# A change to a kernel

A Trainium2 kernel in raw Bass. Each change is traced through the code before it is run; then its result is given, and at the end why.

## The inputs

From the reference program:

~~~python
kernel_name = 'mk_pixart_resid_d4_seqx_r8_c10e00'
~~~

The reference program's inputs, by name, type and shape:

~~~text
x: float32 [64, 64, 128]
ctx_1024: float32 [64, 64, 128]
condB_tau: float32 [64]
fside_BxS2_0: float32 [64, 64]
condB_pt: float32 [64]
_lenS2: int32 [64]
L0_xcond_Wq: float32 [128, 128]
L0_xcond_bq: float32 [128]
L0_xcond_Wk: float32 [128, 128]
L0_xcond_bk: float32 [128]
L0_xcond_Wv: float32 [128, 128]
L0_xcond_bv: float32 [128]
L0_xcond_Wo: float32 [128, 128]
L0_xcond_bo: float32 [128]
L0_ffn_g_info: float32 [12, 2, 128]
L0_ffn_W_qkv: float32 [128, 384]
L0_ffn_W_proj: float32 [128, 128]
L0_ffn_b_proj: float32 [128]
L1_xcond_Wq: float32 [128, 128]
L1_xcond_bq: float32 [128]
L1_xcond_Wk: float32 [128, 128]
L1_xcond_bk: float32 [128]
L1_xcond_Wv: float32 [128, 128]
L1_xcond_bv: float32 [128]
L1_xcond_Wo: float32 [128, 128]
L1_xcond_bo: float32 [128]
L1_ffn_Wg: float32 [128, 8]
L1_ffn_We: float32 [128, 128]
L1_ffn_be: float32 [128]
L2_xcond_W_a: float32 [128, 128]
L2_xcond_W_c: float32 [128, 256]
L2_ffn_gate_w: float32 [128, 8]
L2_ffn_sh_gate: float32 [128, 256]
L2_ffn_sh_up: float32 [128, 256]
L2_ffn_sh_down: float32 [256, 128]
L2_ffn_rt_gate: float32 [8, 128, 256]
L2_ffn_rt_up: float32 [8, 128, 256]
L2_ffn_rt_down: float32 [8, 256, 128]
L3_xcond_Wq: float32 [128, 128]
L3_xcond_bq: float32 [128]
L3_xcond_Wk: float32 [128, 128]
L3_xcond_bk: float32 [128]
L3_xcond_Wv: float32 [128, 128]
L3_xcond_bv: float32 [128]
L3_xcond_Wo: float32 [128, 128]
L3_xcond_bo: float32 [128]
L3_ffn_Wr: float32 [8, 128]
L3_ffn_br: float32 [8]
L3_ffn_W1: float32 [8, 512, 128]
L3_ffn_b1: float32 [8, 512]
L3_ffn_W2: float32 [8, 128, 512]
L3_ffn_b2: float32 [8, 128]
~~~

## The kernel

This version passes the check below. Parts that the changes do not touch are left out, as marked.

~~~python
from contextlib import ExitStack
import numpy as np
import concourse.bass as bass
from concourse import mybir
from concourse.alu_op_type import AluOpType as ALU
ACT = mybir.ActivationFunctionType
AX = mybir.AxisListType
F32 = mybir.dt.float32
BF16 = mybir.dt.bfloat16
I32 = mybir.dt.int32
U32 = mybir.dt.uint32
STOP_AFTER = 99
B, S, D = 64, 64, 128
H, E = 16, 8
G = H // 2
TOK = B * S
TILES = TOK // 128
CHUNK = 512
CHUNKS = TOK // CHUNK
TPC = CHUNK // 128
BPC = CHUNK // S
REG = 5
EPS = 1e-5
VW = E * 2 + 1
NE = 8
CAP = TOK // NE
# ... lines 27 to 33 stand in the diff
    fold = (p[:, None] % S == np.arange(S)[None, :]).astype(np.float32)
    is_reg = (np.arange(S) < REG)[None, :]
    cst = np.concatenate([
        np.eye(128), fold, fold * np.where(is_reg, 0.5, 1.0), np.zeros((128, 64)),
        head[:, None] % 2 == np.arange(2)[None, :], pair[:, None] % 2 == np.arange(2)[None, :],
        pair[:, None] == np.arange(G)[None, :],
        p[:, None] // S == pair[None, :] % 2, p[:, None] // S == np.arange(G)[None, :] % 2,
        np.zeros((128, 112)), head[:, None] == np.arange(H)[None, :], np.zeros((128, 112)),
        head[:, None] == p[None, :] % H, (p[:, None] // H == np.arange(CHUNKS)[None, :]) / H,
        np.repeat(NE - np.arange(NE), TILES)[None, :] + 0 * p[:, None],
        np.tile(np.arange(TILES) > 0, NE)[None, :] + 0 * p[:, None],
        p[:, None] <= p[None, :],
        np.arange(S)[None, :] + 0 * p[:, None], p[:, None] % S,
# ... lines 47 to 52 stand in the diff
    if not isinstance(value, int) or value > 0:
        eng.wait_ge(semaphore, value)
def pipeline(eng, count, period, lag, step):
    first = -(-max(lag + 1, period) // period)
    for k in range(first * period):
        step(k, k // period, k % period, lambda l, k=k: k - l >= 0)
    with eng.Fori(first, count // period) as turn:
        for u in range(period):
            step(turn * period + u, turn, u, lambda l: True)
    for k in range(count, count + lag):
        step(k, k // period, k % period, lambda l, k=k: k - l < count)
def build(nc, a, out):
    ctx = ExitStack()
    with ctx:
        def sb(name, shape, dt=F32):
            return ctx.enter_context(nc.sbuf_tensor(name, shape, dt))
        def pb(name):
            return ctx.enter_context(nc.psum_tensor(name, [128, 512], F32))
        def sem(name):
# ... lines 72 to 78 stand in the diff
        cst = sb("cst", [128, CST_COLS])
        ident = cst[:, 0:128]
        fold2 = cst[:, 128:192]
        fold_self = cst[:, 192:256]
        hp_mask = cst[:, 320:322]
        g2_mask = cst[:, 322:324]
        g_mask = cst[:, 324:332]
        v_mask = cst[:, 332:460]
        v_ones = cst[:, 460:468]
        heads_pad = cst[:, 468:708]
        heads_rep = cst[:, 708:836]
        mean_h = cst[:, 836:844]
        first_w = cst[:, 844:1100]
        not_first = cst[:, 1100:1356]
        upto = cst[:, 1356:1484]
        idx_row = cst[:, 1484:1548]
        idx_col = cst[:, 1548:1549]
        half_f = cst[0:2, 1549:1677]
# ... lines 97 to 102 stand in the diff
        ext = sb("ext", [CHUNKS, 6])
        clsb = sb("clsb", [CHUNKS, 3, CHUNK], BF16)
        neg_class = sb("neg_class", [2, H * REG], BF16)
        reg_den = [sb(f"reg_den{i}", [128, 2, 4]) for i in range(2)]
        reg_out = sb("reg_out", [128, B, REG])
# ... lines 108 to 113 left out
        xn = sb("xn", [128, TPC, D])
        xts = [sb(f"xts{i}", [128, CHUNK]) for i in range(2)]
# ... lines 116 to 119 left out
        rows_sb = sb("rows_sb", [65, TOK], BF16)
        addR = rows_sb[0:3, :]
        clsrow = rows_sb[32:33, :]
        maskR = sb("maskR", [3, TOK], BF16)
# ... lines 124 to 129 left out
        mx = [sb(f"mx{i}", [128, G]) for i in range(2)]
        Pr = [sb(f"Pr{i}", [128, 512]) for i in range(2)]
        Pt = [sb(f"Pt{i}", [128, 512]) for i in range(2)]
# ... lines 133 to 139 stand in the diff
        logit = sb("logit", [128, NE, TILES])
        oh = sb("oh", [128, NE, TILES])
        rt = sb("rt", [128, 4, NE, TILES])
# ... lines 143 to 154 left out
        sc2 = [sb(f"sc2{i}", [128, CHUNK]) for i in range(2)]
# ... lines 156 to 163 left out
        dest = sb("dest", [128, TILES], U32)
        ei = sb("ei", [128, 2, NE], I32)
        ef = sb("ef", [128, 3, NE])
        slots = sb("slots", [128, SLOTS, NE])
# ... lines 168 to 174 stand in the diff
        b1r = maskR[0:3, :]
# ... lines 176 to 183 stand in the diff
        psT = pb("psT")
        psY = pb("psY")
        x_loaded = sem("x_loaded")
# ... lines 187 to 232 left out
        slot_free = sem("slot_free")
# ... lines 234 to 266 left out
        zero_ready = sem("zero_ready")
        zeroed = sem("zeroed")
        xn_kept = sem("xn_kept")
        place_step = sem("place_step")
        score_act = sem("score_act")
# ... lines 272 to 278 stand in the diff
        sh_gate = sem("sh_gate")
        sh_up = sem("sh_up")
        sh_act = sem("sh_act")
# ... lines 282 to 284 left out
        e_turned = sem("e_turned")
        e_xT = sem("e_xT")
        e_hidden = sem("e_hidden")
        e_act = sem("e_act")
        e_h = sem("e_h")
        e_hturned = sem("e_hturned")
# ... lines 291 to 297 stand in the diff
        ones_again = sem("ones_again")
        routed_added = sem("routed_added")
        PLACE_STEPS = [0, 12, 24]
# ... lines 301 to 330 left out
        MOE = [(5, 256, SLOTS, 0), (7, 512, SLOTS, SLOTS)]
# ... lines 332 to 337 left out
        def _(sp):
            sp.dma_start(ctxT[:, 0:1024], a["ctxT"][:, 0:1024]).then_inc(ctx_first, 16)
            sp.dma_start(cst[:, :], a["cst"]).then_inc(cst_loaded, 16)
# ... lines 341 to 348 left out
            sp.dma_start(be[:, :], a["L1_ffn_be"].broadcast_to([128, D])).then_inc(w1f_loaded, 16)
# ... lines 350 to 352 left out
            for h in range(2):
                sp.dma_start(gcols[64 * h:64 * h + 64, 0, :], a["pt2"][h:h + 1, :].broadcast_to([64, TILES])).then_inc(l2_loaded, 16)
            sp.dma_start(rw[:, 0, :], a["L2_ffn_gate_w"]).then_inc(mw_loaded, 16)
# ... lines 356 to 363 stand in the diff
                sp.dma_start(addR[j:j + 1, :].rearrange("o (b k) -> o b k", b=B), dlb[:, j, :]).then_inc(rows_moved, 16)
            sp.wait_ge(rows_moved, 48)
            sp.dma_start(dl[:, 1, :], a["L3_ffn_b1"]).then_inc(b_loaded, 16)
# ... lines 367 to 372 left out
            if STOP_AFTER >= 5:
                sp.wait_ge(win_step, 7)
                sp.wait_ge(win_filled, 1)
                for j in range(2):
# ... lines 377 to 383 stand in the diff
                if m == 0:
                    sp.wait_ge(pv_ready, units_before[3])
                    w_in = wv[:, 0:(NE + 1) * 512]
# ... lines 387 to 408 left out
                                     a["L3_ffn_W2T"][e].rearrange("e (j p) d -> p e j d", p=128)).then_inc(experts_loaded, 16)
                sp.wait_ge(scattered, 16 * TILES * (m + 1))
# ... lines 411 to 423 stand in the diff
                mixture(1)
            final_x = min(STOP_AFTER, 8)
# ... lines 426 to 434 left out
        def _(pool):
            for i in range(2):
                pool.memset(on[i][:, :, :], 0.0).then_inc(consts_ready, 1)
# ... lines 438 to 444 stand in the diff
                             v_ones.unsqueeze(1).broadcast_to([128, B, G])).then_inc(consts_ready, 1)
            def attention(l):
                wb = units_before[l]
                def step(k, turn, u, live):
# ... lines 449 to 451 left out
                    pool.sem_inc(slot_free, 1)
                    pool.tensor_tensor(
                        kbd[s][:, :].rearrange("p (g k) -> p g k", g=G),
                        KT[:, bass.ds(at, S)].unsqueeze(1).broadcast_to([128, G, S]),
                        g_mask[:, :].unsqueeze(2).broadcast_to([128, G, S]), ALU.mult).then_inc(staged, 1)
                    pool.tensor_tensor(
                        qbd[s][:, :].rearrange("p (g k) -> p g k", g=2),
                        QT[:, bass.ds(at, S)].unsqueeze(1).broadcast_to([128, 2, S]),
                        hp_mask[:, :].unsqueeze(2).broadcast_to([128, 2, S]), ALU.mult).then_inc(staged, 1)
# ... lines 461 to 469 left out
                pipeline(pool, B, 4, 0, step)
# ... lines 471 to 475 left out
            def classes():
# ... lines 477 to 479 left out
                pool.memset(by_batch(clsb[:, 1, :])[:, :, 0:REG], 0.0).then_inc(sim_pool, 1)
                pool.wait_ge(sim_step, 6)
                pool.partition_all_reduce(ext[:, 2:4], ext[:, 0:2], CHUNKS, bass.bass_isa.ReduceOp.max).then_inc(sim_pool, 2)
            def registers():
                def step(k, turn, u, live):
                    s, r = u, (u + 1) % 2
                    if live(0):
                        wait_reuse(pool, reg_scores, k - 1)
                        pool.sem_inc(slot_free, 1)
                        pool.tensor_tensor(
                            kbd[s][:, 0:4 * H * REG].rearrange("p (b h q) -> p b h q", b=4, h=H),
                            QT[:, bass.ds(k * 4 * S, 4 * S)].rearrange("p (b s) -> p b s", b=4)[:, :, 0:REG]
                            .unsqueeze(2).broadcast_to([128, 4, H, REG]),
                            heads_pad[:, 112:128].unsqueeze(1).unsqueeze(3).broadcast_to([128, 4, H, REG]),
                            ALU.mult).then_inc(reg_staged, 1)
                    if live(1):
                        wait_reuse(pool, reg_turned, k - 2)
                        pool.wait_ge(reg_rden, k)
                        pool.sem_inc(slot_free, 1)
                        pool.tensor_tensor(
                            th[r][0:H * REG, :].rearrange("p (b j s) -> p b j s", b=4, j=2),
                            Pr[r][0:H * REG, 0:4 * S].rearrange("p (b s) -> p b s", b=4).unsqueeze(2)
                            .broadcast_to([H * REG, 4, 2, S]),
                            reg_den[r][0:H * REG, 1, :].unsqueeze(2).unsqueeze(3).broadcast_to([H * REG, 4, 2, S]),
                            ALU.mult).then_inc(reg_probs, 1)
                pool.wait_ge(sim_step, 10)
                pipeline(pool, REG_STEPS, 2, 1, step)
# ... lines 507 to 516 left out
            if STOP_AFTER >= 5:
                pool.wait_ge(scores_ready, units_before[2])
                pool.memset(maskR[0:2, :], -4.0 * BIG).then_inc(win_filled, 1)
# ... lines 520 to 526 stand in the diff
                    pool.wait_ge(xt_ready, CHUNKS * 4 + k + 1)
                    pool.sem_inc(slot_free, 1)
                    pool.tensor_copy(xt2[u], xts[u][:, :]).then_inc(x2_copied, 1)
                pipeline(pool, CHUNKS, 2, 0, keep_xt)
            def mixture(m):
                ln, F, tiles, before = MOE[m]
                if m == 0:
                    pool.wait_ge(cx_in_psum, CHUNKS)
# ... lines 535 to 560 stand in the diff
                pool.wait_ge(e_hidden, MOE[0][2])
                pool.wait_ge(e_out, MOE[0][2])
                pool.tensor_copy(VB[:, :, :].rearrange("p b (g w) -> p b g w", w=VW)[:, :, :, VW - 1],
                                 v_ones.unsqueeze(1).broadcast_to([128, B, G])).then_inc(ones_again, 1)
# ... lines 565 to 568 left out
        def _(v):
# ... lines 570 to 645 left out
            def prepare(l, ln, tau):
                def step(k, turn, u, live):
                    s = u % 2
                    if live(0):
                        v.wait_ge(xt_in_psum, CHUNKS * ln + k + 1)
                        v.tensor_copy(xts[s][:, :], (psT, psY)[s][:, :]).then_inc(xt_ready, 1)
# ... lines 652 to 667 left out
            def attention(l):
# ... lines 669 to 671 left out
                def step(k, turn, u, live):
                    if masked and live(0):
                        wait_reuse(v, scores_ready, wb + k - 1)
                        v.tensor_copy(addL[u % 2][0:1, :].rearrange("o (j s) -> o j s", j=2),
                                      clsrow[:, bass.ds(k * S, S)]
                                      .unsqueeze(1).broadcast_to([1, 2, S])).then_inc(class_staged, 1)
# ... lines 678 to 688 left out
                    if u % 2 == 0 and live(4):
# ... lines 690 to 695 left out
                        v.reciprocal(rden[:, :].unsqueeze(2), oo[:, :, VW - 1:VW]).then_inc(rden_ready, 1)
# ... lines 697 to 704 left out
                    if u % 2 == 1 and live(7):
# ... lines 706 to 709 left out
                        v.tensor_tensor(xt, psY[:, 0:128], xt, ALU.add).then_inc(x_updated, 1)
# ... lines 711 to 713 left out
            def classes():
# ... lines 715 to 719 left out
                v.tensor_copy(n2g[:, :], psY[:, 0:1]).then_inc(sim_step, 1)
# ... lines 721 to 746 left out
                for j, c in ((0, 0.0), (2, 1.0)):
                    v.memset(by_batch(clsb[:, j, :])[:, :, 0:REG], c).then_inc(sim_step, 1)
            def registers():
                rows = slice(0, H * REG)
                def step(k, turn, u, live):
                    s, r = u, (u + 1) % 2
                    if live(0):
# ... lines 754 to 756 left out
                        v.tensor_reduce(mx[s][rows, 0:4], sc, AX.X, ALU.max).then_inc(reg_max, 1)
# ... lines 758 to 762 left out
                    if live(1):
# ... lines 764 to 768 left out
                        v.reciprocal(reg_den[r][rows, 1, :], reg_den[r][rows, 0, :]).then_inc(reg_rden, 1)
                    if live(3):
                        v.wait_ge(reg_pv, k - 2)
                        wait_reuse(v, reg_folded, k - 4)
                        v.tensor_tensor(sc2[r][rows, :].rearrange("p (b c) -> p b c", b=4),
                                        psO[r][rows, :].rearrange("p (b c) -> p b c", b=4),
                                        own_head.unsqueeze(1).broadcast_to([H * REG, 4, 128]), ALU.mult).then_inc(reg_masked, 1)
                    if live(4):
                        v.wait_ge(reg_folded, k - 3)
                        v.tensor_copy(reg_out[:, bass.ds((k - 4) * 4, 4), :].rearrange("p b q -> p (b q)"),
                                      (psT, psY)[s][:, 0:4 * REG]).then_inc(reg_kept, 1)
# ... lines 780 to 805 left out
            def xt_evac(ln, k, u):
                v.wait_ge(xt_in_psum, CHUNKS * ln + k + 1)
                v.tensor_copy(xts[u][:, :], (psT, psY)[u][:, :]).then_inc(xt_ready, 1)
# ... lines 809 to 838 left out
            def mixture1():
                norms(3)
                def step(k, turn, u, live):
                    if live(0):
                        xt_evac(3, k, u)
                    if live(1):
# ... lines 845 to 848 left out
                        v.tensor_tensor(Yt[:, bass.ds((k - 1) * CHUNK, CHUNK)].rearrange("p (t d) -> p t d", d=D),
                                        psS[r][:, :].rearrange("p (t d) -> p t d", d=D),
                                        be[:, :].unsqueeze(1).broadcast_to([128, TPC, D]), ALU.add).then_inc(y_kept, 1)
# ... lines 852 to 864 left out
                def update(k, turn, u, live):
                    if live(0):
                        v.wait_ge(y_gated, TPC * (k + 1))
                        xc = X[:, bass.ds(k * TPC, TPC), :].rearrange("p t d -> p (t d)")
                        v.tensor_tensor(xc, Yt[:, bass.ds(k * CHUNK, CHUNK)], xc, ALU.add).then_inc(x_updated, TPC)
# ... lines 870 to 873 left out
            def attention2():
                norms(4)
                def step(k, turn, u, live):
                    s, r = u, (u + 1) % 2
                    if live(4):
                        v.wait_ge(th_ready, k - 3)
                        xc = X[:, bass.ds((k - 4) * TPC, TPC), :].rearrange("p t d -> p (t d)")
                        v.tensor_tensor(xc, th[s][:, :], xc, ALU.add).then_inc(x_updated, TPC)
# ... lines 882 to 884 left out
                    if live(0):
# ... lines 886 to 889 left out
                        v.tensor_copy(KT[:, bass.ds(k * CHUNK, CHUNK)], psP[0][:, :]).then_inc(a_ready, 1)
                    if live(2):
# ... lines 892 to 896 left out
                        v.tensor_tensor(cx[s][:, :].rearrange("p (t d) -> p t d", d=D),
                                        psO[0][:, :].rearrange("p (t d) -> p t d", d=D),
                                        den[s][:, 1, :].unsqueeze(2).broadcast_to([128, TPC, D]), ALU.mult).then_inc(cx_ready, 1)
# ... lines 900 to 904 left out
                pipeline(v, CHUNKS, 2, 5, step)
            if STOP_AFTER >= 4:
                mixture1()
            def mixture(m):
                ln, F, tiles, before = MOE[m]
                norms(ln)
                v.wait_ge(mw_loaded, 48)
                def step(k, turn, u, live):
# ... lines 913 to 916 left out
                    if live(1):
                        r = (u + 1) % 2
                        if m == 0:
                            v.wait_ge(xt_ready, CHUNKS * ln + k)
                            v.tensor_copy(KT[:, bass.ds((k - 1) * CHUNK, CHUNK)], xts[r][:, :]).then_inc(xT_kept, 1)
# ... lines 922 to 926 left out
                        else:
                            v.tensor_tensor(dst, src, rb[:, :].unsqueeze(2).broadcast_to([128, NE, TPC]), ALU.add).then_inc(logit_ready, 1)
                pipeline(v, CHUNKS, 2, 1, step)
# ... lines 930 to 943 left out
                done(v.tensor_tensor(slots[:, :, :], slot_no.unsqueeze(2).broadcast_to([128, SLOTS, NE]),
                                     ef[:, 1, :].unsqueeze(1).broadcast_to([128, SLOTS, NE]), ALU.is_ge))
# ... lines 946 to 948 left out
                done(v.scalar_tensor_tensor(rt[:, 0, :, :], ef[:, 2, :].unsqueeze(2).broadcast_to([128, NE, TILES]), 128.0,
# ... lines 950 to 956 left out
                done(v.tensor_copy(dest[:, :], gate[:, 2, :]))
# ... lines 958 to 968 left out
                        v.tensor_tensor(xc, psO[(u + 1) % 2][:, :], xc, ALU.add).then_inc(sh_added, 1)
                if m == 0:
# ... lines 971 to 976 stand in the diff
                        v.tensor_copy(xT[s], (psT, psY)[s][:, 0:128]).then_inc(e_xT, 1)
                    if live(1):
                        r = (s + 1) % 2
                        if m == 0:
                            v.wait_ge(e_act, before + k)
                            wait_reuse(v, e_hturned, before + k - 2)
                            v.tensor_tensor(hb[r][:, 0:F], act2[r][:, 0:F], psS[r][:, F:2 * F], ALU.mult).then_inc(e_h, 1)
                    if live(2):
                        v.wait_ge(e_hturned, before + k - 1)
                        wait_reuse(v, e_out, before + k - 3)
                        v.tensor_copy(hT[s][:, 0:F], psP[s][:, 0:F]).then_inc(e_hT, 1)
                pipeline(v, tiles, 8, 2, expert_step)
                if m == 0:
# ... lines 990 to 996 stand in the diff
                        v.tensor_tensor(xc, QT[:, bass.ds(k * CHUNK, CHUNK)], xc, ALU.add).then_inc(x_updated, TPC)
                    if m == 0 and live(1):
                        for t in range(TPC):
                            tile_stats(6, (k - 1) * TPC + t)
                pipeline(v, CHUNKS, 2, 1, update)
# ... lines 1002 to 1015 left out
        def _(act):
            act.dma_start(W[0][:, :, :], a["W"][0].rearrange("j d e -> d j e")).then_inc(w0_loaded, 16)
            act.dma_start(bqkv[:, :, :].rearrange("p l j -> p (l j)"), a["bqkv"]).then_inc(w0_loaded, 16)
            act.dma_start(tau_b[:, :], a["condB_tau"].rearrange("(o b) -> o b", o=1).broadcast_to([128, B])).then_inc(side_loaded, 16)
            act.dma_start(gcol[:, 0:1], a["g_first"]).then_inc(g_loaded, 16)
            act.dma_start(dl[:, 0, :], a["fside_BxS2_0"]).then_inc(side_loaded, 16)
            act.dma_start(bo[:, :, :].rearrange("p l d -> p (l d)"), a["bo"].broadcast_to([128, 4 * D])).then_inc(w_loaded, 16)
# ... lines 1023 to 1030 left out
            def normalise(ln, k):
                wait_reuse(act, xt_in_psum, CHUNKS * ln + k)
                for j in range(TPC):
                    t = k * TPC + j
                    act.activation(xn[:, j, :], X[:, bass.ds(t, 1), :].rearrange("p o d -> p (o d)"),
                                   ACT.Identity, bias=nmr[:, bass.ds(t, 1)],
                                   scale=rstd[:, bass.ds(t, 1)]).then_inc(xn_ready, 1)
            def double(l, c, src, slot):
                wait_reuse(act, v_proj, 2 * (CHUNKS * l + c - 1))
                act.activation(xd[slot][:, :, :, :], src.rearrange("p (b s) -> p b s", b=BPC).unsqueeze(2)
                               .broadcast_to([128, BPC, 2, S]), ACT.Copy).then_inc(doubled, 1)
            def take_keys(l, c, slot):
                act.wait_ge(k_proj, CHUNKS * l + c + 1)
                act.activation(KT[:, bass.ds(c * CHUNK, CHUNK)], psP[slot][:, :], ACT.Identity,
                               bias=bqkv[:, l, 1:2]).then_inc(k_ready, 1)
            def keys(l):
                def step(k, turn, u, live):
                    if live(0):
                        if l == 0:
                            act.wait_ge(ctx_first if isinstance(k, int) and k < 2 else ctx_loaded,
                                        16 if isinstance(k, int) and k < 2 else 48)
                        double(l, k, ctxT[:, bass.ds(k * CHUNK, CHUNK)], u)
                    if live(1):
                        take_keys(l, k - 1, (u + 1) % 2)
                pipeline(act, CHUNKS, 2, 1, step)
            def prepare(l, ln, cross):
                def step(k, turn, u, live):
                    if live(0):
                        normalise(ln, k)
                    if live(1) and not cross:
                        r = (u + 1) % 2
                        act.wait_ge(xt_ready, CHUNKS * ln + k)
                        double(l, k - 1, xts[r][:, :], r)
                        take_keys(l, k - 1, r)
                pipeline(act, CHUNKS, 2, 1, step)
            def attention(l):
                wb = units_before[l]
                def step(k, turn, u, live):
# ... lines 1069 to 1077 left out
                    if u % 2 == 1 and live(5):
# ... lines 1079 to 1082 left out
                        act.activation(ots[o][:, :], psT[:, 0:128], ACT.Copy).then_inc(ot_evac, 1)
                pipeline(act, B, 4, 5, step)
            def classes():
                act.wait_ge(q_ready, 2 * CHUNKS)
                for c in range(CHUNKS):
                    wait_reuse(act, sq_summed, c - 1)
                    act.activation(sq[c % 2][:, :], QT[:, CHUNK * c:CHUNK * c + CHUNK], ACT.Square).then_inc(squared, 1)
# ... lines 1090 to 1093 left out
            def registers():
                rows = slice(0, H * REG)
                def step(k, turn, u, live):
                    s = u
                    if live(0):
                        act.wait_ge(reg_shifted, k + 1)
                        act.activation(Pr[s][rows, 0:4 * S], Pr[s][rows, 0:4 * S], ACT.Exp).then_inc(reg_exp, 1)
                    if live(2):
                        act.wait_ge(reg_turned, k - 1)
                        wait_reuse(act, reg_pv, k - 3)
                        act.activation(Pt[s][:, 0:4 * H * REG], psP[s][:, 0:4 * H * REG], ACT.Copy).then_inc(reg_evac, 1)
# ... lines 1105 to 1125 left out
            def mixture1():
# ... lines 1127 to 1129 left out
                pipeline(act, CHUNKS, 2, 0, step)
# ... lines 1131 to 1138 left out
                pipeline(act, CHUNKS, 2, 0, gated)
            def attention2():
                rstds(4)
                def step(k, turn, u, live):
# ... lines 1143 to 1153 left out
                    if live(3):
                        act.wait_ge(c_in_psum, k - 2)
                        wait_reuse(act, x_updated, TILES * 4 + TPC * (k - 4))
                        act.activation(th[r][:, :], psS[1][:, :], ACT.Tanh).then_inc(th_ready, 1)
# ... lines 1158 to 1164 left out
                pipeline(act, CHUNKS, 2, 3, step)
            if STOP_AFTER >= 4:
                mixture1()
            def mixture(m):
                ln, F, tiles, before = MOE[m]
                rstds(ln)
                def step(k, turn, u, live):
                    wait_reuse(act, xn_kept, CHUNKS * m + k)
                    normalise(ln, k)
                pipeline(act, CHUNKS, 2, 0, step)
                if m == 0:
# ... lines 1176 to 1182 left out
                    pipeline(act, CHUNKS, 2, 0, shared_step)
                def expert_step(k, turn, u, live):
                    s = u % 2
                    if live(1):
                        r = (s + 1) % 2
                        act.wait_ge(e_hidden, before + k)
                        if m == 0:
                            wait_reuse(act, e_h, before + k - 2)
                            act.activation(act2[r][:, 0:F], psS[r][:, 0:F], ACT.Silu).then_inc(e_act, 1)
                        else:
                            wait_reuse(act, e_hturned, before + k - 2)
                            act.activation(hb[r][:, 0:F], psS[r][:, 0:F], ACT.Relu).then_inc(e_h, 1)
                    if live(3):
# ... lines 1196 to 1202 stand in the diff
                    act.wait_ge(sh_out, CHUNKS)
                pipeline(act, tiles, 8, 3, expert_step)
            if STOP_AFTER >= 5:
# ... lines 1206 to 1216 left out
        def _(pe):
# ... lines 1218 to 1230 left out
            def keys(l):
                def step(k, turn, u, live):
                    pe.wait_ge(doubled, CHUNKS * l + k + 1)
                    project_kv(l, k, ctxT[:, bass.ds(k * CHUNK, CHUNK)], u)
                pipeline(pe, CHUNKS, 2, 0, step)
            def prepare(l, ln, cross):
                w = W[l]
                def step(k, turn, u, live):
                    s = u % 2
                    if live(0):
                        pe.wait_ge(xn_ready, TPC * (CHUNKS * ln + k + 1))
                        wait_reuse(pe, xt_ready, CHUNKS * ln + k - 1)
                        for j in range(TPC):
                            mm = pe.transpose((psT, psY)[s][:, 128 * j:128 * j + 128], xn[:, j, :], ident)
                        mm.then_inc(xt_in_psum, 1)
                    if live(1):
# ... lines 1247 to 1250 left out
                        pe.matmul(psS[r][:, :], w[:, 0, :], xts[r][:, :], start=True, stop=True).then_inc(q_proj, 1)
                        if not cross:
                            project_kv(l, c, xts[r][:, :], r)
                pipeline(pe, CHUNKS, 2, 1, step)
            def attention(l, add):
# ... lines 1256 to 1259 left out
                def step(k, turn, u, live):
                    s = u % 2
                    if live(0):
# ... lines 1263 to 1267 left out
                        rows, left = (2, addL[s]) if masked else (3, onesr)
                        row = add[0:rows, bass.ds(k * S, S)]
                        pe.matmul(psS[s][:, :].rearrange("p (g k) -> p g k", g=G), left[:, :],
                                  row.unsqueeze(1).broadcast_to([rows, G, S]),
                                  start=False, stop=True).then_inc(scores_ready, 1)
                    if live(1):
# ... lines 1274 to 1276 left out
                        for g in range(4):
                            mm = pe.transpose(psP[r][:, 128 * g:128 * g + 128], Pr[r][:, 128 * g:128 * g + 128], ident)
                        mm.then_inc(p_turned, 1)
                    if live(2):
                        r = s
                        pe.wait_ge(p_evac, wb + k - 1)
                        us = (u + 2) % 4
# ... lines 1284 to 1342 left out
            def attention2():
# ... lines 1344 to 1347 left out
                def step(k, turn, u, live):
# ... lines 1349 to 1361 left out
                    if live(0):
                        turn_x(4, k, u)
                        wait_reuse(pe, a_ready, k)
                        pe.matmul(psP[0][:, :], wa[:, 0, :], ctxT[:, bass.ds(k * CHUNK, CHUNK)], start=True, stop=True).then_inc(a_in_psum, 1)
# ... lines 1366 to 1374 left out
                    if live(2):
                        pe.wait_ge(at_ready, k - 1)
                        wait_reuse(pe, cx_ready, k - 2)
                        for j in range(TPC):
                            mm = pe.matmul(psO[0][:, 128 * j:128 * j + 128], at2[s][:, 128 * j:128 * j + 128],
                                           QT[:, bass.ds((k - 2) * CHUNK + 128 * j, 128)], start=True, stop=True)
                        mm.then_inc(cx_in_psum, 1)
                    if live(1):
# ... lines 1383 to 1385 left out
                        pe.matmul(psS[0][:, :], half[:, :], maskR[0:2, bass.ds((k - 1) * CHUNK, CHUNK)], start=True, stop=False)
                        for j in range(TPC):
                            mm = pe.matmul(psS[0][:, 128 * j:128 * j + 128], xts[r][:, 128 * j:128 * j + 128],
                                           KT[:, bass.ds((k - 1) * CHUNK + 128 * j, 128)], start=False, stop=(j == TPC - 1))
                        mm.then_inc(s2_ready, 1)
                pipeline(pe, CHUNKS, 2, 3, step)
            def mixture(m):
                ln, F, tiles, before = MOE[m]
                pe.wait_ge(mw_loaded, 48)
                def step(k, turn, u, live):
                    if live(0):
                        turn_x(ln, k, u)
                    if live(1):
# ... lines 1399 to 1401 left out
                        for j in range(TPC):
                            mm = pe.matmul(psO[r][:, NE * j:NE * j + NE], xts[r][:, 128 * j:128 * j + 128], rw[:, m, :],
                                           start=True, stop=True)
                        mm.then_inc(route_pe, 1)
                pipeline(pe, CHUNKS, 2, 1, step)
                ranks(m + 1)
                pe.wait_ge(experts_loaded, 16 * (6 if m == 0 else 10))
                def shared_step(k, turn, u, live):
                    if live(0):
                        for j in range(2):
                            for half, ps, made, free, n in ((0, psS, sh_gate, sh_act, 2 * k + j - 1), (1, psP, sh_up, sh_hid, 2 * k + j - 1)):
                                wait_reuse(pe, free, n)
                                at = NE * 512 + 256 * half + 128 * j
                                pe.matmul(ps[j][:, :], wv[:, at:at + 128], KT[:, bass.ds(k * CHUNK, CHUNK)],
# ... lines 1416 to 1426 left out
                if m == 0:
                    pe.wait_ge(xT_kept, CHUNKS)
                    pe.wait_ge(route_step, ROUTE_STEPS * 2)
                    pipeline(pe, CHUNKS, 2, 1, shared_step)
# ... lines 1431 to 1437 left out
                def expert_step(k, turn, u, live):
                    nonlocal next_e
                    s = u % 2
                    if live(0):
# ... lines 1442 to 1449 stand in the diff
                        pe.wait_ge(e_xT, before + k)
                        wait_reuse(pe, e_h, before + k - 2)
# ... lines 1452 to 1458 left out
                    if live(2):
                        pe.wait_ge(e_h, before + k - 1)
                        wait_reuse(pe, e_hT, before + k - 3)
                        for j in range(F // 128):
                            mm = pe.transpose(psP[s][:, 128 * j:128 * j + 128], hb[s][:, 128 * j:128 * j + 128], ident)
                        mm.then_inc(e_hturned, 1)
                    if live(3):
                        r = (s + 1) % 2
                        pe.wait_ge(e_hT, before + k - 2)
                        wait_reuse(pe, e_y, before + k - 4)
# ... lines 1469 to 1475 left out
                pipeline(pe, tiles, 8, 3, expert_step)
            def classes():
                pe.wait_ge(sim_step, 2)
                pe.wait_ge(k_ready, 2 * CHUNKS)
                pe.matmul(psY[:, 0:1], heads_rep, gcol[:, 1:2], start=True, stop=True).then_inc(sim_pe, 1)
                pe.wait_ge(q_ready, 2 * CHUNKS)
                for c in range(CHUNKS):
                    mm = pe.matmul(psS[1][:, :], guide_pad[:, 112 - H * c:240 - H * c], QT[:, CHUNK * c:CHUNK * c + CHUNK],
# ... lines 1484 to 1490 left out
                pe.sem_inc(sim_pe, 1)
# ... lines 1492 to 1495 left out
            def registers():
                rows, cols = slice(0, H * REG), H * REG
                pe.wait_ge(v_ready, 2 * CHUNKS * 2)
                def step(k, turn, u, live):
                    s, r = u, (u + 1) % 2
                    if live(0):
                        pe.wait_ge(reg_staged, k + 1)
                        wait_reuse(pe, reg_shifted, k - 1)
                        pe.matmul(psS[s][rows, 0:4 * S], neg_class[:, :], maskR[0:2, bass.ds(k * 4 * S, 4 * S)],
                                  start=True, stop=False)
                        for b in range(4):
                            mm = pe.matmul(psS[s][rows, S * b:S * b + S], kbd[s][:, cols * b:cols * b + cols],
                                           KT[:, bass.ds(k * 4 * S + S * b, S)], start=False, stop=(b == 3))
                        mm.then_inc(reg_scores, 1)
                    if live(2):
                        pe.wait_ge(reg_probs, k - 1)
                        wait_reuse(pe, reg_evac, k - 3)
                        for b in range(4):
                            mm = pe.transpose(psP[s][:, cols * b:cols * b + cols], th[s][rows, 128 * b:128 * b + 128],
                                              ident[rows, 0:cols])
                        mm.then_inc(reg_turned, 1)
                    if live(3):
                        pe.wait_ge(reg_evac, k - 2)
                        wait_reuse(pe, reg_masked, k - 4)
                        for b in range(4):
                            vb = VB[:, bass.ds((k - 3) * 4 + b, 1), :].rearrange("p o (g w) -> p (o g) w", w=VW)
                            mm = pe.matmul(psO[r][rows, 128 * b:128 * b + 128], Pt[r][:, cols * b:cols * b + cols],
# ... lines 1523 to 1561 left out
            if STOP_AFTER >= 7:
                pe.wait_ge(e_y, SLOTS)
                pe.wait_ge(e_hT, SLOTS)
# ... lines 1565 to 1610 left out
~~~

## The check

Each version is built for the chip and then run in the instruction-level simulator with its race detector on. The run must end, and the outputs must be finite and agree with the reference within bounds. A version can fail by a data race, a semaphore race, a deadlock, NaN or inf, wrong values, a read of memory that it has not written, or a refusal by the build. The simulator fills memory that was never written with NaN and refuses most reads of bytes that still belong to an earlier tile.

## Change 1, to the kernel above

~~~diff
--- before.py
+++ after.py
@@ -27,7 +27,7 @@
 WINDOW, DEV_POW = 16.0, 128.0
 BIG = float(2 ** 60)
 SLOTS = -(-(TOK // 128 + 8 - 1) // 4) * 4
-CST_COLS = 332 + 128 + G + 240 + 128 + 8 + 256 + 256 + 128 + 64 + 1 + 128 + SLOTS + 128 + REG
+CST_COLS = 332 + 128 + G + 240 + 128 + 8 + 256 + 256 + 128 + 64 + 1 + 128 + SLOTS + 128 + REG + TILES + SLOTS
 def constants():
     p = np.arange(128)
     head, pair = p // E, p // (2 * E)
@@ -47,6 +47,7 @@
         p[None, :] // S == p[:, None],
         np.arange(SLOTS)[None, :] + 0 * p[:, None],
         p[:, None] // REG == head[None, :], 0.5 * (p[:, None] % REG == np.arange(REG)[None, :]),
+        128 * (SLOTS + np.arange(TILES))[None, :] + p[:, None], 128 * np.arange(SLOTS)[None, :] + p[:, None],
     ], axis=1).astype(np.float32)
     return cst
 def wait_reuse(eng, semaphore, value):
@@ -72,7 +73,8 @@
             return ctx.enter_context(nc.semaphore(name))
         X = sb("X", [128, TILES, D])
         ctxT = sb("ctxT", [128, TOK])
-        QT = sb("QT", [128, TOK])
+        QT = sb("QT", [128, TILES * (D + 1)])
+        rows_of_x = QT[:, :].rearrange("p (t d) -> p t d", d=D + 1)
         KT = sb("KT", [128, TOK])
         VB = sb("VB", [128, B, G * VW])
         xd = [sb(f"xd{i}", [128, BPC, 2, S]) for i in range(2)]
@@ -97,6 +99,8 @@
         slot_no = cst[:, 1677:1677 + SLOTS]
         own_head = cst[0:H * REG, 1677 + SLOTS:1805 + SLOTS]
         fold_reg = cst[0:H * REG, 1805 + SLOTS:1805 + SLOTS + REG]
+        row_no = cst[:, 1805 + SLOTS + REG:1805 + SLOTS + REG + TILES]
+        spare_row = cst[:, 1805 + SLOTS + REG + TILES:]
         gcol = sb("gcol", [128, 2])
         guide_pad = sb("guide_pad", [128, 240])
         n2g = sb("n2g", [128, 1])
@@ -133,7 +137,8 @@
         rden = sb("rden", [128, 2 * G])
         on = [sb(f"on{i}", [128, 2, H * E]) for i in range(2)]
         ots = [sb(f"ots{i}", [128, 128]) for i in range(2)]
-        th = [sb(f"th{i}", [128, CHUNK]) for i in range(2)]
+        xl = [sb(f"xl{i}", [128, TPC * (D + 1)]) for i in range(2)]
+        th = [xl[i][:, 0:CHUNK] for i in range(2)]
         n2 = [kbd[0], kbd[1], Pt[0], Pt[1], Pr[0]]
         sq = [Pr[1], th[1]]
         simr = th[0][0:CHUNKS, :]
@@ -168,7 +173,9 @@
         slotf = sb("slotf", [128, SLOTS])
         slot_e = sb("slot_e", [128, SLOTS], I32)
         wv = VB[:, :, :].rearrange("p b c -> p (b c)")
-        xl, ys = th, xts
+        ys = xts
+        by_row = lambda x: x[:, :].rearrange("p (t d) -> p t d", d=D + 1)
+        to_row = [sb(f"to_row{i}", [128, TPC], U32) for i in range(2)]
         xT = [Pr[i][:, 0:128] for i in range(2)]
         sh_h = [kbd, Pt]
         hb, hT, act2 = kbd, Pt, sc2
@@ -176,8 +183,8 @@
         b2r = sb("b2r", [3, NE * D], BF16)
         b2l = sb("b2l", [64, 3, 16])
         b2b = sb("b2b", [64, 3, 16], BF16)
-        xs_dram = nc.dram_tensor("xs_dram", [SLOTS * 128, D], F32).ap()
-        ys_dram = nc.dram_tensor("ys_dram", [SLOTS * 128, D], F32).ap()
+        xs_dram = [nc.dram_tensor(f"xs_dram{m}", [SLOTS * 128, D + 1], F32).ap() for m in range(2)]
+        ys_dram = nc.dram_tensor("ys_dram", [SLOTS * 128 + TOK, D], F32).ap()
         psS = [pb("psS0"), pb("psS1")]
         psP = [pb("psP0"), pb("psP1")]
         psO = [pb("psO0"), pb("psO1")]
@@ -272,7 +279,10 @@
         scattered = sem("scattered")
         experts_loaded = sem("experts_loaded")
         tiles_loaded = [sem(f"tiles_loaded{i}") for i in range(2)]
-        tiles_stored = [sem(f"tiles_stored{i}") for i in range(2)]
+        rows_out = [sem(f"rows_out{i}") for i in range(2)]
+        rows_back = [sem(f"rows_back{i}") for i in range(4)]
+        numbered = sem("numbered")
+        row_nos = sem("row_nos")
         scored = sem("scored")
         rows_scaled = sem("rows_scaled")
         xT_kept = sem("xT_kept")
@@ -291,7 +301,6 @@
         e_hT = sem("e_hT")
         e_out = sem("e_out")
         e_y = sem("e_y")
-        gathered = sem("gathered")
         b_split = sem("b_split")
         b_rows = sem("b_rows")
         b_loaded = sem("b_loaded")
@@ -356,8 +365,9 @@
             sp.dma_start(rw[:, 1, :], a["L3_ffn_WrT"]).then_inc(mw_loaded, 16)
             sp.dma_start(rb[:, :], a["L3_ffn_br"].broadcast_to([128, NE])).then_inc(mw_loaded, 16)
             sp.wait_ge(zero_ready, 1)
-            sp.dma_start(xs_dram.rearrange("(t p) d -> p t d", p=128),
-                         th[0][:, 0:128].unsqueeze(1).broadcast_to([128, SLOTS, 128])).then_inc(zeroed, 16)
+            for m in range(2):
+                sp.dma_start(xs_dram[m].rearrange("(t p) d -> p t d", p=128),
+                             xl[0][:, 0:D + 1].unsqueeze(1).broadcast_to([128, SLOTS, D + 1])).then_inc(zeroed, 16)
             wmaskb_by_tile = [wmaskb[32 * j:32 * j + 32, :] for j in range(2)]
             sp.wait_ge(delta_split, 5)
             for j in range(3):
@@ -377,7 +387,7 @@
                     sp.dma_start(maskR[j:j + 1, :].rearrange("o (t j k) -> o t j k", j=2, k=S)[:, :, j, :],
                                  wmaskb_by_tile[j]).then_inc(win_rows, 16)
                 sp.wait_ge(staged, 2 * units_before[3])
-                sp.dma_start(QT[:, :].rearrange("p (t d) -> p t d", d=D),
+                sp.dma_start(QT[:, 0:TOK].rearrange("p (t d) -> p t d", d=D),
                              a["ctx_1024"].rearrange("b s d -> (b s) d").rearrange("(t p) d -> p t d", p=128)).then_inc(ctx2_loaded, 16)
             def mixture(m):
                 ln, F, tiles, before = MOE[m]
@@ -411,13 +421,15 @@
                 def groups(dram, k):
                     return dram[bass.ds(k * 512, 512), :].rearrange("(t p) d -> p t d", p=128)
                 def step(k, turn, u, live):
-                    if live(0):
-                        wait_reuse(sp, e_turned, (before + 4 * k - 4) if not isinstance(k, int) or k > 1 else 0)
-                        sp.dma_start(xl[u][:, :].rearrange("p (t d) -> p t d", d=D), groups(xs_dram, k)).then_inc(tiles_loaded[u], 16)
-                    if live(2):
-                        sp.wait_ge(e_y, before + 4 * k - 4)
-                        sp.dma_start(groups(ys_dram, k - 2), ys[u][:, :].rearrange("p (t d) -> p t d", d=D)).then_inc(tiles_stored[u], 16)
-                pipeline(sp, tiles // 4, 2, 2, step)
+                    wait_reuse(sp, e_xT, (before + 4 * k - 4) if not isinstance(k, int) or k > 1 else 0)
+                    sp.dma_start(by_row(xl[u]), groups(xs_dram[m], k)).then_inc(tiles_loaded[u], 16)
+                pipeline(sp, tiles // 4, 2, 0, step)
+                for i in range(2):
+                    sp.wait_ge(rows_out[i], 16 * (tiles // 2) * (m + 1))
+                ys_rows = ys_dram[SLOTS * 128:, :].rearrange("(t p) d -> p t d", p=128)
+                for q in range(4):
+                    sp.dma_start(QT[:, 0:TOK].rearrange("p (t d) -> p t d", d=D)[:, 8 * q:8 * q + 8, :],
+                                 ys_rows[:, 8 * q:8 * q + 8, :]).then_inc(rows_back[q], 16)
             if STOP_AFTER >= 6:
                 mixture(0)
             if STOP_AFTER >= 8:
@@ -438,7 +450,7 @@
             pool.memset(onesr[:, :], 1.0).then_inc(consts_ready, 1)
             pool.memset(ones_row[:, :], 1.0).then_inc(consts_ready, 1)
             pool.memset(ones128[:, :], 1.0).then_inc(consts_ready, 1)
-            pool.memset(th[0][:, 0:128], 0.0).then_inc(zero_ready, 1)
+            pool.memset(xl[0][:, 0:D + 1], 0.0).then_inc(zero_ready, 1)
             pool.wait_ge(cst_loaded, CST_DMAS * 16)
             pool.tensor_copy(half[:, :], half_f).then_inc(half_ready, 1)
             pool.tensor_copy(VB[:, :, :].rearrange("p b (g w) -> p b g w", w=VW)[:, :, :, VW - 1],
@@ -520,7 +532,7 @@
             if STOP_AFTER >= 5:
                 pool.wait_ge(ctx2_loaded, 16)
                 pool.wait_ge(gauss_ready, 1)
-                rows = QT[:, :].rearrange("p (t d) -> p t d", d=D)
+                rows = QT[:, 0:TOK].rearrange("p (t d) -> p t d", d=D)
                 pool.tensor_tensor(rows, rows, gcols[:, 1, :].unsqueeze(2).broadcast_to([128, TILES, D]), ALU.mult).then_inc(gauss_ready, 1)
                 def keep_xt(k, turn, u, live):
                     wait_reuse(pool, c_in_psum, k - 1)
@@ -535,26 +547,29 @@
                 def step(k, turn, u, live):
                     pool.wait_ge(xn_ready, TPC * (CHUNKS * ln + k + 1))
                     pool.sem_inc(slot_free, 1)
-                    pool.tensor_copy(QT[:, bass.ds(k * CHUNK, CHUNK)], xn[:, :, :].rearrange("p t d -> p (t d)")).then_inc(xn_kept, 1)
+                    pool.tensor_copy(QT[:, bass.ds(k * TPC * (D + 1), TPC * (D + 1))].rearrange("p (t d) -> p t d", d=D + 1)[:, :, 0:D],
+                                     xn[:, :, :]).then_inc(xn_kept, 1)
                 pipeline(pool, CHUNKS, 2, 0, step)
+                pool.tensor_copy(rows_of_x[:, :, D], row_no).then_inc(numbered, 1)
+                pool.wait_ge(numbered, m + 1)
                 pool.wait_ge(xn_kept, CHUNKS * (m + 1))
-                pool.wait_ge(zeroed, 16)
+                pool.wait_ge(zeroed, 32)
                 if m == 0:
                     pool.wait_ge(scored, 2)
-                    rows = QT[:, :].rearrange("p (t d) -> p t d", d=D)
+                    rows = rows_of_x[:, :, 0:D]
                     pool.tensor_tensor(rows, rows, gate[:, 3, :].unsqueeze(2).broadcast_to([128, TILES, D]),
                                        ALU.mult).then_inc(rows_scaled, 1)
                     pool.wait_ge(rows_scaled, 1)
                 pool.wait_ge(place_step, PLACE_STEPS[m + 1])
                 for t in range(TILES):
-                    pool.indirect_dma_start(xs_dram[:, :], bass.IndirectOffsetOnAxis(dest[:, t:t + 1], 0),
-                                            QT[:, D * t:D * t + D], None).then_inc(scattered, 16)
-                for i in range(2):
-                    pool.wait_ge(tiles_stored[i], 16 * (tiles // 8) * (m + 1))
-                pool.wait_ge(scattered, 16 * TILES * (m + 1))
-                for t in range(TILES):
-                    pool.indirect_dma_start(QT[:, D * t:D * t + D], None, ys_dram[:, :],
-                                            bass.IndirectOffsetOnAxis(dest[:, t:t + 1], 0)).then_inc(gathered, 16)
+                    pool.indirect_dma_start(xs_dram[m][:, :], bass.IndirectOffsetOnAxis(dest[:, t:t + 1], 0),
+                                            rows_of_x[:, t, :], None).then_inc(scattered, 16)
+                def put_back(k, turn, u, live):
+                    pool.wait_ge(e_y, before + k + 1)
+                    pool.sem_inc(slot_free, 1)
+                    pool.indirect_dma_start(ys_dram[:, :], bass.IndirectOffsetOnAxis(to_row[u // 4][:, u % 4:u % 4 + 1], 0),
+                                            ys[u // 4][:, 128 * (u % 4):128 * (u % 4) + 128], None).then_inc(rows_out[u // 4], 16)
+                pipeline(pool, tiles, 8, 0, put_back)
             if STOP_AFTER >= 6:
                 mixture(0)
             if STOP_AFTER >= 7:
@@ -971,6 +986,11 @@
                     pipeline(v, CHUNKS, 2, 1, shared_step)
                 def expert_step(k, turn, u, live):
                     s = u % 2
+                    if u % 4 == 0 and live(0):
+                        v.wait_ge(e_turned, before + k + 1)
+                        wait_reuse(v, rows_out[u // 4], 64 * (tiles // 8) * m + 64 * turn)
+                        v.tensor_tensor(to_row[u // 4][:, :], by_row(xl[u // 4])[:, :, D], spare_row[:, bass.ds(k, TPC)],
+                                        ALU.max).then_inc(row_nos, 1)
                     if live(0):
                         v.wait_ge(e_turned, before + k + 1)
                         wait_reuse(v, e_hidden, before + k - 1)
@@ -990,7 +1010,8 @@
                     v.wait_ge(sh_added, CHUNKS)
                     if STOP_AFTER >= 7:
                         keys(3)
-                v.wait_ge(gathered, 16 * TILES * (m + 1))
+                for q in range(4):
+                    v.wait_ge(rows_back[q], 16 * (m + 1))
                 def update(k, turn, u, live):
                     if live(0):
                         xc = X[:, bass.ds(k * TPC, TPC), :].rearrange("p t d -> p (t d)")
@@ -1196,7 +1217,7 @@
                         act.wait_ge(e_out, before + k - 2)
                         us = (u + 5) % 8
                         if us % 4 == 0:
-                            wait_reuse(act, tiles_stored[us // 4], 16 * (tiles // 8) * m + 16 * (turn - (1 if u < 3 else 0)))
+                            wait_reuse(act, rows_out[us // 4], 64 * (tiles // 8) * m + 64 * (turn - (1 if u < 3 else 0)))
                         act.activation(ys[us // 4][:, 128 * (us % 4):128 * (us % 4) + 128], psO[(s + 1) % 2][:, 0:128],
                                        ACT.Copy).then_inc(e_y, 1)
                 if m == 0:
@@ -1442,8 +1463,7 @@
                         if u % 4 == 0:
                             pe.wait_ge(tiles_loaded[u // 4], 16 * (tiles // 8) * m + 16 * (turn + 1))
                         wait_reuse(pe, e_xT, before + k - 1)
-                        pe.transpose((psT, psY)[s][:, 0:128], xl[u // 4][:, 128 * (u % 4):128 * (u % 4) + 128],
-                                     ident).then_inc(e_turned, 1)
+                        pe.transpose((psT, psY)[s][:, 0:128], by_row(xl[u // 4])[:, u % 4, 0:D], ident).then_inc(e_turned, 1)
                     if live(1):
                         r = (s + 1) % 2
                         e_in = expert_of(k - 1) if u == 0 or next_e is None else next_e
~~~

### Trace

1. Inventory, in diff order.
- `CST_COLS` and `constants()` gain TILES + SLOTS columns.
- `QT` grows to 32*129 columns, with the view `rows_of_x`.
- `row_no` and `spare_row` are views of `cst`.
- `xl` becomes two [128, 516] tensors and `th` their first 512 columns. `ys = xts`, and `by_row` and `to_row` are new.
- `xs_dram` becomes two tensors of 129-wide rows; `ys_dram` gains TOK rows.
- `rows_out`, `rows_back`, `numbered` and `row_nos` replace `tiles_stored` and `gathered`.
- Two zeroing DMAs now feed `zeroed`. The ctx load is restricted to `QT[:, 0:TOK]`.
- SP loads wait on `e_xT`; stores go, and four loads into QT come.
- Pool memsets 129 columns, numbers rows, scatters 129-wide rows and scatters results in `put_back`.
- V computes `to_row` and waits on `rows_back`. ACT waits on `rows_out`. PE reads `by_row(xl)`.

2. Constants. SLOTS = ceil(39/4)*4 = 40. The old width is 332+128+8+240+128+8+256+256+128+64+1+128+40+128+5 = 1850, and 1805+40+5 = 1850. `row_no` is therefore columns 1850 to 1881 and `spare_row` 1882 to 1921, in the order of the two appended arrays. Both agree with 1922 columns.

3. Row numbers. A token row carries 128*(40+t)+p, from 5120 to 9215, and `ys_dram` has 5120+4096 = 9216 rows. An empty slot carries 0 in column D, and `spare_row` gives 128*i+p below 5120. `ALU.max` picks the token number for a filled slot and a unique spare row otherwise. All values are below 2^24, so the fp32 datapath is exact. The read side, `ys_dram[SLOTS * 128:, :]` with "(t p) d -> p t d", inverts the numbering.

4. Does column D hold stale numbers in an empty slot for m=1? Each m has its own `xs_dram[m]`, both are zeroed from 129 memset columns, and Pool waits `zeroed` at 32 before scattering. Closed. The m=0 scale touches only `rows_of_x[:, :, 0:D]`, so the numbers survive; m=1 rewrites them after QT was reused.

5. The `zeroed` semaphore now receives two 16s. The printed wait is for the full 32, which no subset meets. What orders the reads of `xl[0]` before the first later write of `th[0]` (`simr`, then Pool in `registers`)? The deciding lines are left out; no printed line settles it. An unchanged wait at 16 there would be a fault, but none is printed, so this stays an open risk.

6. New operands.
- V's `tensor_tensor` reads `by_row(xl[..])[:, :, D]` as [128,4] with step 129 and `spare_row[:, ds(k,4)]`. The largest k is 36, ending at 40. Both inputs start at partition 0; the output is U32 in SBUF.
- The scatter source `rows_of_x[:, t, :]` is [128,129], matching the destination row.
- PE reads [128,128] with unit step.
- `th[r][0:H*REG, :]` is a slice of an AP, still 512 wide.
- No operand is a GpSimd access to PSUM.

7. SP loads: `pipeline(sp, 10, 2, 0)` gives k=0,1 and then turns 1 to 4. k=2 waits `e_xT` >= 4 (m=0), k=3 waits 8, k=9 waits 32. Group k reuses the buffer of tiles 4k-8 to 4k-5. `e_xT` at 4k-4 follows V's copy of tile 4k-5, which waited for that tile's transpose. V's `to_row` read for that group came earlier in V's strict FIFO. Both readers are closed. For m=1, k=0,1 have no reuse wait, but SP first waits `scattered` at 1024, whose scatters wait on V's placement, after m=0's expert loop.

8. V's read of all four tiles: `e_turned` >= before+k+1 follows PE's wait on `tiles_loaded` for the whole group, so the four columns have landed.

9. `rows_out` counts, 4 DMAs of 16 = 64 per half and turn. V at turn 1, half 0 waits 64; at turn 4, 256; in m=1 turn 0, 320. Could a later DMA fill the count? DMAs of the current group need `e_y`, which needs `e_xT` of that group, issued after V's wait. At most 64*turn can then have been posted on that half, so the value is met only by all of them. The Trainium skill warns of two in-flight DMAs sharing a semaphore; here every wait is for the complete total.

10. ACT: tile k-3, us=(u+5)%8. us=0 at u=3 and us=4 at u=7, so the `u < 3` branch never meets us%4==0. k=3 waits 0, k=11 (turn 1) waits 64, k=35 waits 256. The last group, k=39, u=7, turn 4, waits 256 on half 1. Reuse of `ys` is covered.

11. Pool `put_back`: k=0 waits `e_y` 1, k=39 waits 40, m=1 ends at 80. `to_row` was written by V before the same tile's `e_xT`, and the chain PE, ACT, `e_y` reaches Pool. Its later rewrite waits for `rows_out`. Every scatter names distinct rows within one mixture, so none overlaps another there.

12. Deadlock? V at tile 8 needs tiles 0 to 3 stored. Tile 3's output is ACT step 6, needing PE step 6 and V step 5, all before V step 8. Pool has nothing between scatters and `put_back` that waits on a later V step. SP has issued groups 0 and 1 beforehand. No cycle appears.

13. SP at the end: 16*20*(m+1) = 320 and 640 match 20 DMAs per half. It then overwrites QT; its scatter readers ended at SP's earlier `scattered` wait. V waits each `rows_back[q]` for 16, then 32, one DMA per m. The m=1 scatters into `ys_dram` follow V's update, hence these reads.

14. Removed waits: Pool's `scattered` wait is gone, but Pool's `e_y` wait descends from SP's. The `numbered` copy into QT follows `cx_in_psum` in m=0 and `xn_ready` in m=1, and is waited before the scatter. Column D is disjoint from the `xn` copies.

15. Growth is 128+288+32+32 bytes per partition; the total cannot be formed from the print.

16. Weighing: every printed new access closes. The riskiest is the reuse of `to_row` and `ys` under in-flight scatters, closed by the `rows_out` waits for full totals. What remains is the unprinted ordering of the second zeroing DMA against `th[0]`. The forecast is a pass, with a race there as the main alternative.

Verdict before the run: it passes the check (chance of passing: 71 in 100).

### Result

The version passed the check.

## Why change 1 passed

A near version failed with a data race:

~~~text
RaceCondition: Single-core race (core 0)
WRITE(ys_dram) without proper synchronization with prior op WRITE(ys_dram) that updates rows_out0 to 80, but this WRITE only waited on rows_out0 >= 64. Both are SDMA packets (numbered per (queue, engine) ring, over the whole run, in the order their producers registered them): prior is packet #40 on SWDGE queue 0 (qPoolDynamic) engine 8; current is packet #45 on SWDGE queue 0 (qPoolDynamic) engine 8: same ring (engine 8), but no packet from #40 up to (not including) #45 carries DMB or WB, and a bit on the later packet itself orders nothing before it. Remedy: DMB or WB on the earlier packet (or  [cut]
[cut]
~~~

From that version to this one (the hunks that bear on the fault; one other is left out):

~~~diff
--- before.py
+++ after.py
@@ -28,5 +28,5 @@
 BIG = float(2 ** 60)
 SLOTS = -(-(TOK // 128 + 8 - 1) // 4) * 4
-CST_COLS = 332 + 128 + G + 240 + 128 + 8 + 256 + 256 + 128 + 64 + 1 + 128 + SLOTS + 128 + REG + TILES + 1
+CST_COLS = 332 + 128 + G + 240 + 128 + 8 + 256 + 256 + 128 + 64 + 1 + 128 + SLOTS + 128 + REG + TILES + SLOTS
 def constants():
     p = np.arange(128)
@@ -48,5 +48,5 @@
         np.arange(SLOTS)[None, :] + 0 * p[:, None],
         p[:, None] // REG == head[None, :], 0.5 * (p[:, None] % REG == np.arange(REG)[None, :]),
-        128 * np.arange(1, TILES + 1)[None, :] + p[:, None], p[:, None],
+        128 * (SLOTS + np.arange(TILES))[None, :] + p[:, None], 128 * np.arange(SLOTS)[None, :] + p[:, None],
     ], axis=1).astype(np.float32)
     return cst
@@ -101,5 +101,5 @@
         fold_reg = cst[0:H * REG, 1805 + SLOTS:1805 + SLOTS + REG]
         row_no = cst[:, 1805 + SLOTS + REG:1805 + SLOTS + REG + TILES]
-        lane = cst[:, 1805 + SLOTS + REG + TILES:]
+        spare_row = cst[:, 1805 + SLOTS + REG + TILES:]
         gcol = sb("gcol", [128, 2])
         guide_pad = sb("guide_pad", [128, 240])
@@ -185,5 +185,5 @@
         b2b = sb("b2b", [64, 3, 16], BF16)
         xs_dram = [nc.dram_tensor(f"xs_dram{m}", [SLOTS * 128, D + 1], F32).ap() for m in range(2)]
-        ys_dram = nc.dram_tensor("ys_dram", [TOK + 128, D], F32).ap()
+        ys_dram = nc.dram_tensor("ys_dram", [SLOTS * 128 + TOK, D], F32).ap()
         psS = [pb("psS0"), pb("psS1")]
         psP = [pb("psP0"), pb("psP1")]
@@ -427,5 +427,5 @@
                 for i in range(2):
                     sp.wait_ge(rows_out[i], 16 * (tiles // 2) * (m + 1))
-                ys_rows = ys_dram[128:, :].rearrange("(t p) d -> p t d", p=128)
+                ys_rows = ys_dram[SLOTS * 128:, :].rearrange("(t p) d -> p t d", p=128)
                 for q in range(4):
                     sp.dma_start(QT[:, 0:TOK].rearrange("p (t d) -> p t d", d=D)[:, 8 * q:8 * q + 8, :],
@@ -990,5 +990,6 @@
                         v.wait_ge(e_turned, before + k + 1)
                         wait_reuse(v, rows_out[u // 4], 64 * (tiles // 8) * m + 64 * turn)
-                        v.tensor_scalar(to_row[u // 4][:, :], by_row(xl[u // 4])[:, :, D], lane, None, ALU.max).then_inc(row_nos, 1)
+                        v.tensor_tensor(to_row[u // 4][:, :], by_row(xl[u // 4])[:, :, D], spare_row[:, bass.ds(k, TPC)],
+                                        ALU.max).then_inc(row_nos, 1)
                     if live(0):
                         v.wait_ge(e_turned, before + k + 1)
~~~

The easiest place to break is the destination row of an empty slot in `put_back`. A token slot carries its own number, but an empty slot carries 0, and up to four scatters of a half are issued with only `e_y` waits between them. `spare_row[:, bass.ds(k, TPC)]` under `ALU.max` gives tile i the rows 128*i+p, all below 5120, while tokens take 5120 to 9215. No two scatters of one mixture then name the same row.

The near version took `lane`, which is p for every tile, so empty slots on one partition in two tiles both wrote row p. Its message fits: the prior write raises `rows_out0` to 80, the fifth scatter of half 0 (tile 8), and the later write had waited only for 64. The pair is likely tiles 8 and 13. The message supplies the deciding rule: two writes of the same bytes in same-ring packets, without DMB or WB between them and without a wait that covers the earlier one's completion, are unordered. The Trainium skill's DMA page agrees that one queue does not order two DMAs' writes.

Between mixtures the spare rows are reused. There SP's full `rows_out` waits, then V's `rows_back` waits before its update, come before the second mixture's results. Those near-version rows lay below the `ys_dram[128:, :]` read, so that collision would not reach an output; on a chip, not run.

The trace in hindsight. Step 3, with step 11's "Every scatter names distinct rows", decided it. Steps 9, 10 and 13 recount correctly: 64 per half and turn, ACT waits of 64 and 256, and 320 and 640 at the end. Step 5 left open the ordering of the two zeroing reads of `xl[0]` before the first later write of `th[0]`, on left-out lines; the pass shows the simulator's race detector found none there. Step 15 left the space total open, and the build accepted it. The first settles nothing about the chip.

To carry over. When results are scattered by a row number carried with the data, check what number padding rows get. Where padding rows are written too, make those rows distinct across all scatters in flight, or separate the scatters by a full completion wait.
